# A change to a kernel

A Trainium2 kernel in raw Bass. Each change is traced through the code before it is run; then its result is given, and at the end why.

## The inputs

The reference program's inputs, by name, type and shape:

~~~text
x: float32 [3125, 128]
src: int32 [53125]
dst: int32 [53125]
edge_attr_32: float32 [53125, 32]
L0_gnn_Wq: float32 [128, 128]
L0_gnn_bq: float32 [128]
L0_gnn_Wk: float32 [128, 128]
L0_gnn_bk: float32 [128]
L0_gnn_Wv: float32 [128, 128]
L0_gnn_bv: float32 [128]
L0_gnn_We: float32 [32, 8]
L0_gnn_be: float32 [8]
L0_gnn_Wo: float32 [128, 128]
L0_gnn_bo: float32 [128]
L1_gnn_W: float32 [128, 128]
L1_gnn_b: float32 [128]
~~~

## The kernel

This version passes the check below. Parts that the changes do not touch are left out, as marked.

~~~python
from contextlib import ExitStack
import numpy as np
import concourse.bass as bass
from concourse import mybir
F32 = mybir.dt.float32
BF16 = mybir.dt.bfloat16
F16 = mybir.dt.float16
I32 = mybir.dt.int32
ALU = mybir.AluOpType
ACT = mybir.ActivationFunctionType
AX_X = mybir.AxisListType.X
P = 128
N = 3125
NT = 25
NPAD = NT * P
E = 53125
T = 13
GE = P * T
GROUPS = -(-E // GE)
H = 8
# ... lines 21 to 29 left out
HI, LO = 50, 64
PCH = 5
CH = [(0, 4), (4, 8), (8, 12), (12, 13)]
NCH = len(CH)
TA = CH[2][1]
class Steps:
    def __init__(self, nc, eng, sem, base):
        self.nc, self.eng, self.sem, self.base, self.k = nc, eng, sem, base, 0
    def mark(self, ins):
        self.k += 1
        ins.then_inc(self.sem, 1)
# ... lines 41 to 47 left out
def wait_apart(eng, sem, value, passed):
    if not isinstance(value, int):
        value = eng.to_reg(value)
    eng.wait_ge(*passed)
    eng.wait_ge(sem, value)
NA = 11
# ... lines 54 to 57 left out
ROW0 = [min(max(round((t + 0.5) * P * N / E - W / 2), 0), P - W) for t in range(T)]
BANKS = [(0, 4), (4, 8), (8, 12), (12, 16), (16, 20), (20, 24), (24, NT)]
HALVES = [(0, 4), (4, 7)]
# ... lines 61 to 66 stand in the diff
NN1 = 13
def rsqrt(link, y, v, t, meanwhile=None):
    nc_v = link.nc.vector
# ... lines 70 to 80 left out
def build(nc, x, src_t, dst_t, dst_before, dst_after, dst_first, dst_run, src_run, attr, wqkv, bqkv, we, be, wo, bo, w1t, b1,
          ident_in, iota_in, imj_in, out):
    q_tab = nc.dram_tensor("q_tab", (NPAD, D), F32, kind="Internal").ap()
    kv_tab = nc.dram_tensor("kv_tab", (NPAD, 2 * D), F32, kind="Internal").ap()
    x2_tab = nc.dram_tensor("x2_tab", (NPAD, D + 1), F32, kind="Internal").ap()
    hs_tab = nc.dram_tensor("hs_tab", (NPAD, D), F32, kind="Internal").ap()
    dinv_tab = nc.dram_tensor("dinv_tab", (NPAD, 1), F32, kind="Internal").ap()
# ... lines 88 to 94 stand in the diff
        def pb(name, shape, dt=F32):
            return ctx.enter_context(nc.psum_tensor(name, shape, dt))
        def sem(name):
            return ctx.enter_context(nc.semaphore(name))
        ident = sb("ident", [P, P])
        iota = sb("iota", [P, P])
        imj = sb("imj", [P, P])
# ... lines 102 to 113 left out
        dst_i = sb("dst_i", [P, GROUPS, T], I32)
# ... lines 115 to 119 left out
        base_f = sb("base_f", [P, GROUPS])
# ... lines 121 to 123 left out
        dloc = sb("dloc", [P, GROUPS, T])
        fwd_reset = sb("fwd_reset", [P, GROUPS, T])
        bwd_reset = sb("bwd_reset", [P, GROUPS, T])
        fwd_reset8 = sb("fwd_reset8", [P, GROUPS, H, T])
        bwd_reset8 = sb("bwd_reset8", [P, GROUPS, H, T])
# ... lines 129 to 136 stand in the diff
        oh_hi = sb("oh_hi", [P, 2, HI, T], BF16)
        rep_hi = sb("rep_hi", [P, LO, T], BF16)
        nloc = sb("nloc", [P, GROUPS, T])
# ... lines 140 to 154 left out
        S = sb("S", [P, 2, T, P])
        ST = sb("ST", [P, 2, T, P])
# ... lines 157 to 226 left out
        same_dst, same_src, far_dst, dst_rep, src_rep = [ST[:, 0, i, :] for i in range(5)]
        sc_rep = S[:, 0, 0:H, :]
        sc_seen = S[:, 1, 0:H, :]
# ... lines 230 to 237 left out
        ps_s = [pb(f"ps_s{i}", [P, 512]) for i in range(2)]
# ... lines 239 to 241 left out
        ps_f = pb("ps_f", [P, 512])
# ... lines 243 to 254 left out
        s_line = sem("s_line")
        s_pool0 = sem("s_pool0")
        s_dv0 = sem("s_dv0")
# ... lines 258 to 263 stand in the diff
        s_ber = sem("s_ber")
        s_zero = sem("s_zero")
        s_xn = sem("s_xn")
# ... lines 267 to 278 left out
        s_kv = [[sem(f"s_kv{i}_{c}") for c in range(NCH)] for i in range(2)]
        s_S = sem("s_S")
        s_Sa = sem("s_Sa")
        s_Sab = sem("s_Sab")
        s_nloc = sem("s_nloc")
        s_stp = sem("s_stp")
        s_st = sem("s_st")
        s_qt = sem("s_qt")
# ... lines 287 to 371 left out
        def known(g):
            return isinstance(g, int)
# ... lines 374 to 377 left out
        def _(sp):
# ... lines 379 to 381 left out
            for dst, src in ((wqkv_s[:], wqkv), (bqkv_s[:], bqkv.partition_broadcast(P)), (ident[:], ident_in)):
                sp.dma_start(dst, src).then_inc(s_w, 16)
            for dst, src in ((iota[:], iota_in), (imj[:], imj_in),
                             (dst_i[:].rearrange("p g t -> p (g t)"), dst_t),
                             (src_i[:].rearrange("p g t -> p (g t)"), src_t),
                             (before_i[:], dst_before), (after_i[:], dst_after),
                             (first_i[:], dst_first.partition_broadcast(P)),
# ... lines 389 to 391 left out
                             (bo_s[:], bo), (w1_s[:], w1t), (b1_s[:], b1.partition_broadcast(P))):
# ... lines 393 to 400 left out
                sp.dma_start(node_rows(kv_tab)[:, rows, :], qkv[:, c % 2, :, D:3 * D]).then_inc(s_tab[c % 2], 16)
            sp.wait_ge(s_partrow, 2)
# ... lines 403 to 414 stand in the diff
                sp.dma_start(attr_s[:, b, 0:3, :],
# ... lines 416 to 421 stand in the diff
                sp.dma_start(qwin[:, b, :], q_tab[bass.ds(w, P), :]).then_inc(s_qwin[b], 16)
            def load_nodes(g, b):
                w = base_of(g)
                if not (known(g) and g < 2):
                    wait_apart(sp, s_x2, 2 * g - 2, (s_base, 1))
                sp.dma_start(xwin[:, b, 0:D], x[bass.ds(w, P), :]).then_inc(s_xwin[b], 16)
            def store_nodes(g, b):
                w = base_of(g)
                wait_apart(sp, s_x2, 2 * g + 2, (s_base, 1))
                if not (known(g) and g == 0):
                    wait_apart(sp, s_x2st, 16 * g, (s_base, 1))
                sp.dma_start(x2_tab[bass.ds(w, P), :], x2[:, b, :]).then_inc(s_x2st, 16)
            in_order = orderly(sp, (s_base, 1))
# ... lines 435 to 454 left out
            with sp.Else():
# ... lines 456 to 459 left out
                with sp.Fori(0, TILES) as k:
                    wait_apart(sp, s_e_idx, 2 * k + 2, (s_base, 1))
                    sp.dma_start(e_attr, attr.rearrange("g (t e) p -> (g t) e p", e=EF)[bass.ds(k, 1)]
                                 .rearrange("o e p -> e (o p)")).then_inc(s_e_attr, 16)
                sp.wait_ge(s_e_put[0], 16 * TILES)
                sp.wait_ge(s_e_put[1], 16 * TILES)
                with sp.Fori(0, NT) as n:
                    sp.dma_start(e_old, state_tab[bass.ds(n * P, P), :]).then_inc(s_n_got, 16)
                    sp.dma_start(e_kv[:, 0:D], x[bass.ds(n * P, P), :]).then_inc(s_n_got, 16)
                    wait_apart(sp, s_n_x2, 2 * n + 2, (s_base, 1))
                    sp.dma_start(x2_tab[bass.ds(n * P, P), :], x2[:, 0, :]).then_inc(s_n_put, 16)
                    wait_apart(sp, s_n_put, 16 * n + 16, (s_base, 1))
# ... lines 472 to 482 left out
            def load_window(g, b):
                w = base_of(g)
                if not (known(g) and g < 2):
                    wait_apart(sp, s_y1, g - 1, (s_base, 1))
                sp.dma_start(xwin[:, b, 0:D], x2_tab[bass.ds(w, P), 0:D]).then_inc(s_xw1[b], 16)
                sp.dma_start(xwin[:, b, D:D + 1], dinv_tab[bass.ds(w, P), :]).then_inc(s_xw1[b], 16)
            def store_out(g, b):
                w = base_of(g)
                wait_apart(sp, s_y1, g + 1, (s_base, 1))
                if not (known(g) and g == 0):
                    wait_apart(sp, s_yst, 16 * g, (s_base, 1))
                sp.dma_start(out[bass.ds(w, P), :], y_out[:, b, :]).then_inc(s_yst, 16)
# ... lines 495 to 504 left out
            with sp.Else():
# ... lines 506 to 508 left out
                sp.wait_ge(s_e_put1, 16 * TILES)
                def node_tile(n, rows=P):
                    sp.dma_start(e_old[:, 0:D], sum_tab[bass.ds(n * P, P), :]).then_inc(s_n_got1, 16)
                    sp.dma_start(xwin[:, 0, 0:D], x2_tab[bass.ds(n * P, P), 0:D]).then_inc(s_n_got1, 16)
                    sp.dma_start(xwin[:, 0, D:D + 1], dinv_tab[bass.ds(n * P, P), :]).then_inc(s_n_got1, 16)
                    wait_apart(sp, s_n_y1, n + 1, (s_base, 1))
                    sp.dma_start(out[bass.ds(n * P, rows), :], y_out[0:rows, 0, :]).then_inc(s_n_put1, 16)
                    wait_apart(sp, s_n_put1, 16 * n + 16, (s_base, 1))
# ... lines 517 to 579 left out
        def _(dve):
# ... lines 581 to 590 left out
            def set_idx(g, b, ready):
                V.tensor_copy(idx[:, b, :], src_i[:, g, :] if known(g) else
                              src_i[:, bass.ds(g, 1), :].rearrange("p g t -> p (g t)")).then_inc(ready, 1)
# ... lines 594 to 611 left out
            def norm_tile(i):
                if i >= 4:
                    dve.wait_ge(s_xnT, i - 3)
                V.tensor_scalar(xn[:, i % 4, :], xt[:, i, 0:D], mv[:, i, 0:1], rs_a[:, i:i + 1],
                                ALU.subtract, ALU.mult).then_inc(s_xn, 1)
# ... lines 617 to 628 left out
            GT3 = [P, GROUPS, T]
            c0, c1_, c2_, c3 = 0, GROUPS * (T - 1), GROUPS * T, 2 * GROUPS * T
            c4, c5 = c3 + GROUPS + 2, c3 + GROUPS + 2 + DG * T
            def structure(i):
# ... lines 633 to 635 left out
                if i == 3:
                    pre.mark(V.tensor_scalar(base_f[:], first_f[:], float(N - P), None, ALU.min))
                    pre.mark(V.memset(delta[:, 0:1], 0.0))
                if i == 4:
                    V.tensor_copy(base_i[:], base_f[:]).then_inc(s_base, 1)
                    pre.mark(V.tensor_tensor(delta[:, 1:], base_f[:, 1:], base_f[:, :-1], ALU.subtract))
# ... lines 642 to 648 stand in the diff
                if i == 7:
                    pre.mark(V.tensor_tensor(checks[:, c0:c1_].rearrange("p (g t) -> p g t", g=GROUPS),
                                             dst_i[:, :, 1:], dst_i[:, :, :-1], ALU.is_lt))
                if i == 8:
                    pre.mark(V.tensor_tensor(checks[:, c1_:c2_], dst_i[:, :, 0], before_i[:], ALU.is_lt))
# ... lines 654 to 659 stand in the diff
                if i == 10:
                    pre.mark(V.tensor_scalar(checks[:, c5:].rearrange("p (g t) -> p g t", g=DG), run_row[:], 0.0, None,
                                             ALU.is_lt))
                    pre.mark(V.tensor_scalar(checks[:, c3:c3 + GROUPS], delta[:], float(P), None, ALU.is_gt))
                    pre.mark(V.tensor_scalar(checks[:, c3 + GROUPS:c3 + GROUPS + 1], base_f[:, 0:1], 0.0, None, ALU.is_gt))
                    pre.mark(V.tensor_scalar(checks[:, c3 + GROUPS + 1:c4], base_f[:, GROUPS - 1:], float(N - P), None,
# ... lines 666 to 677 left out
            pre.mark(V.tensor_tensor(ofirst[:], first_f[:], base_f[:], ALU.subtract))
            pre.mark(V.tensor_tensor(part_reset[:, 0, :], dst_i[:, :, T - 1], before_i[:], ALU.not_equal))
            pre.mark(V.tensor_tensor(part_reset[:, 1, :], dst_i[:, :, 0], after_i[:], ALU.not_equal))
            pre.mark(V.tensor_tensor(fwd_reset[:, :, 1:], dst_i[:, :, 1:], dst_i[:, :, :-1], ALU.not_equal))
            pre.mark(V.memset(fwd_reset[:, :, 0:1], 1.0))
            pre.mark(V.tensor_tensor(bwd_reset[:, :, :-1], dst_i[:, :, 1:], dst_i[:, :, :-1], ALU.not_equal))
            pre.mark(V.memset(bwd_reset[:, :, T - 1:T], 1.0))
            pre.mark(V.tensor_tensor(fwd_mask[:], dst_i[:], before_i[:].unsqueeze(2).to_broadcast(GT3), ALU.not_equal))
            pre.then(V.tensor_tensor(bwd_mask[:], dst_i[:], after_i[:].unsqueeze(2).to_broadcast(GT3), ALU.not_equal))
            V.tensor_scalar(nloc[:], dloc[:], -1.0, None, ALU.mult).then_inc(s_nloc, 1)
# ... lines 688 to 692 left out
            def col(tile, g):
                return tile[:, g:g + 1] if known(g) else tile[:, bass.ds(g, 1)]
            def col3(tile, g):
                return (tile[:, g:g + 1, :] if known(g) else tile[:, bass.ds(g, 1), :]).rearrange("p g t -> p (g t)")
            def shift_matrix(g, b, used, ready):
                if not (known(g) and g < 2):
                    dve.wait_ge(used, g - 1)
                V.tensor_scalar(shift[:, b, :], imj[:], col(delta, g), None, ALU.is_equal).then_inc(ready, 1)
# ... lines 701 to 706 stand in the diff
            V.tensor_copy(part_rows[0:GROUPS, :], ps_b[0:GROUPS, 0:P]).then_inc(s_partrow, 1)
            V.tensor_copy(part_rows[GROUPS:, :], ps_b[GROUPS:2 * GROUPS, 0:P][:, ::-1]).then_inc(s_partrow, 1)
            pre.mark(V.tensor_copy(iota_b[:], iota[:]))
            pre.mark(V.tensor_copy(rep_hi[:], iota[:, 0:LO].unsqueeze(2).to_broadcast([P, LO, T])))
# ... lines 711 to 717 left out
            def source_one_hots(g, b, parts=(0, 1)):
                if 0 in parts and not (known(g) and g < 2):
                    dve.wait_ge(s_hist, g - 1)
                for i in parts:
                    oh, part, m = ((oh_hi, hi_f, HI), (oh_lo, lo_f, LO))[i]
                    V.tensor_tensor(oh[:, b], col3(part, g).unsqueeze(1).to_broadcast([P, m, T]),
                                    rep_hi[:, 0:m, :], ALU.is_equal).then_inc(s_oh, 1)
            def add_counts(g):
# ... lines 726 to 728 left out
                V.tensor_tensor(od_s[:], od_s[:], ps_f[0:HI, 3 * D:3 * D + LO], ALU.add).then_inc(s_od, 1)
            def flat(tile):
                return tile[:].rearrange("p h t -> p (h t)")
            def reset8(tile, g):
                return (tile[:, g:g + 1] if known(g) else tile[:, bass.ds(g, 1)]).rearrange("p g h t -> p (g h t)")
            def lines(g):
                return (line[:, g:g + 1, :] if known(g) else line[:, bass.ds(g, 1), :]).rearrange("p g t -> p (g t)")
            def mask8(tile, g):
                return col3(tile, g).unsqueeze(1).to_broadcast([P, H, T])
            def scores(g, b, st, more):
                def product(c):
                    t0, t1 = CH[c]
                    w = t1 - t0
                    dve.wait_ge(s_kv[b][c], 16 * w * ((g - b) // 2 + 1) if known(g) else (g + (2 - b)) * (8 * w))
                    dve.wait_ge(s_qt, NCH * g + c + 1)
# ... lines 744 to 747 left out
                def per_head(c):
                    t0, t1 = CH[c]
                    dve.wait_ge(s_prod, NCH * g + c + 1)
# ... lines 751 to 785 left out
            def scan_partitions_back(g, b, st):
# ... lines 787 to 790 left out
                st.then(V.tensor_tensor(dfac[:], c1[:, b, 0:1], c2[:, 0:1], ALU.subtract))
                V.tensor_scalar(dfac[:], dfac[:], 0.0, None, ALU.min).then_inc(s_dfac, 1)
            def shifted(g, b, st):
                dve.wait_ge(s_cbT, g + 1)
                st.then(V.tensor_tensor(tmp8[:], mask8(bwd_mask, g), p_c2.unsqueeze(2).to_broadcast([P, H, T]), ALU.add))
                st.then(V.tensor_tensor(tmp8[:], bx[:], tmp8[:], ALU.max))
                V.tensor_tensor(z[:], sc[:], tmp8[:], ALU.subtract).then_inc(s_z, 1)
            def factor(g):
                dve.wait_ge(s_fac, g + 1)
                V.scalar_tensor_tensor(out=facd[:], in0=ident[0:H, 0:H], scalar=fac[:], in1=ident[0:H, 0:H],
                                       op0=ALU.mult, op1=ALU.subtract).then_inc(s_facd, 1)
            def weigh(g, b):
                dve.wait_ge(s_p, g + 1)
                w4 = wv[:, :, 0:C].rearrange("p t (h e) -> p t h e", e=DH + 1)
                V.tensor_tensor(w4[:, :, :, 0:DH], kv[:, b, :, D:2 * D].rearrange("p t (h d) -> p t h d", d=DH),
                                w4[:, :, :, DH:DH + 1].to_broadcast([P, T, H, DH]), ALU.mult).then_inc(s_wv, 1)
            def combine(g, b, st, edges, more, next_st):
# ... lines 808 to 810 left out
                if more:
                    shift_matrix(g + 2, b, s_rc, s_S)
                st.sync()
                st.mark(V.tensor_tensor(R[:, b, 0:C].rearrange("p (h e) -> p h e", h=H),
                                        p_rc[:, 0:C].rearrange("p (h e) -> p h e", h=H),
# ... lines 816 to 821 stand in the diff
                    scan_partitions(g + 1, 1 - b, next_st)
                dve.wait_ge(s_R, g + 1)
                r3 = R[:, b, 0:C].rearrange("p (h e) -> p h e", h=H)
                st.mark(V.tensor_scalar(rden[:].unsqueeze(2), r3[:, :, DH:DH + 1], 1e-10, None, ALU.add))
# ... lines 826 to 829 left out
                V.tensor_tensor(agn[:].rearrange("p (h d) -> p h d", h=H), r3[:, :, 0:DH],
                                rden[:].unsqueeze(2).to_broadcast([P, H, DH]), ALU.mult).then_inc(s_agn, 1)
            def new_rows(g, b):
# ... lines 833 to 836 left out
                V.tensor_tensor(x2[:, b, 0:D], ps_f[:, D:2 * D], xwin[:, b, 0:D], ALU.add).then_inc(s_x2, 1)
# ... lines 838 to 842 left out
            def step(g, b, edges=True, nodes=True, more=True, far=True):
                A = Steps(nc, dve, s_dA, NA * g)
                B = Steps(nc, dve, s_dB, NB * (g - 1))
                if edges:
                    scores(g, b, A, more)
                if nodes:
                    combine(g - 1, 1 - b, B, edges, edges and more, A)
                    B.check(NB)
                else:
                    scan_partitions(g, b, A)
# ... lines 853 to 858 stand in the diff
                        set_idx(g + 2, b, s_idx)
                    scan_partitions_back(g, b, A)
                    shifted(g, b, A)
                if nodes:
                    new_rows(g - 1, 1 - b)
                if edges:
# ... lines 865 to 867 left out
                    A.check(NA)
            source_one_hots(0, 0)
            def tile_ids(k, st, idx_ready, rep_ready):
                V.tensor_copy(e_idx[:, 0:1], dst_i[:].rearrange("p g t -> p (g t)")[:, bass.ds(k, 1)]).then_inc(idx_ready, 1)
                V.tensor_copy(e_idx[:, 1:2], src_i[:].rearrange("p g t -> p (g t)")[:, bass.ds(k, 1)]).then_inc(idx_ready, 1)
# ... lines 873 to 876 left out
            def edge_tile(k):
# ... lines 878 to 880 left out
                st.mark(V.tensor_scalar(same_dst, ps_s[0][:, 0:P], e_ids[:, 0:1], None, ALU.is_equal))
                st.then(V.tensor_scalar(same_src, ps_s[0][:, P:2 * P], e_ids[:, 1:2], None, ALU.is_equal))
                st.mark(V.tensor_scalar(far_dst, same_dst, 1.0, -BIG, ALU.subtract, ALU.mult))
# ... lines 884 to 889 left out
                V.tensor_copy(sc_rep, e_sc[:].unsqueeze(2).to_broadcast([P, H, P])).then_inc(s_e_sc, 1)
# ... lines 891 to 896 left out
                V.tensor_tensor(e_exp[:, 0, :], e_old[:, 0:H], e_new[:, 0:H], ALU.subtract).then_inc(s_e_z, 1)
                V.tensor_tensor(e_exp[:, 1, :], e_sc[:], e_new[:, 0:H], ALU.subtract).then_inc(s_e_z, 1)
# ... lines 899 to 902 left out
                V.tensor_copy(w3[:, :, DH:DH + 1], e_exp[:, 1, :].unsqueeze(2)).then_inc(s_e_wv, 1)
                V.tensor_tensor(w3[:, :, 0:DH], e_kv[:, D:2 * D].rearrange("p (h d) -> p h d", h=H),
                                e_exp[:, 1, :].unsqueeze(2).to_broadcast([P, H, DH]), ALU.mult).then_inc(s_e_wv, 1)
# ... lines 906 to 914 left out
            def node_tile(n):
# ... lines 916 to 920 left out
                V.tensor_tensor(agn[:].rearrange("p (h d) -> p h d", h=H), old3[:, :, 0:DH],
                                rden[:].unsqueeze(2).to_broadcast([P, H, DH]), ALU.mult).then_inc(s_n_agn, 1)
                dve.wait_ge(s_n_o, n + 1)
                V.tensor_tensor(x2[:, 0, 0:D], ps_f[:, D:2 * D], e_kv[:, 0:D], ALU.add).then_inc(s_n_x2, 1)
                V.tensor_copy(x2[:, 0, D:D + 1], e_old[:, H + C:SC]).then_inc(s_n_x2, 1)
                st.check(NN)
            def edge_tile1(k):
# ... lines 928 to 930 left out
                V.tensor_scalar(same_dst, ps_s[0][:, 0:P], e_ids[:, 0:1], None, ALU.is_equal).then_inc(s_e_same1, 1)
# ... lines 932 to 936 left out
            def node_tile1(n):
# ... lines 938 to 947 left out
                V.scalar_tensor_tensor(out=y_out[:, 0, :], in0=agn[:], scalar=a_, in1=xwin[:, 0, 0:D],
                                       op0=ALU.mult, op1=ALU.add).then_inc(s_n_y1, 1)
# ... lines 950 to 955 stand in the diff
                    step(2 * n, 0)
                    step(2 * n + 1, 1)
                step(GROUPS - 2, 0, far=False)
                step(GROUPS - 1, 1, more=False, far=False)
                step(GROUPS, 0, edges=False)
            with dve.Else():
                dve.wait_ge(s_Sa, NCH - 1)
# ... lines 963 to 967 left out
                with dve.Fori(0, TILES) as k:
# ... lines 969 to 976 left out
            M_.then(V.tensor_scalar(src_hi, src_hi, ROUND, None, ALU.subtract))
# ... lines 978 to 992 left out
            for i in range(NT):
                if i >= 4:
                    dve.wait_ge(s_xn2T, i - 3)
                V.tensor_scalar(xn[:, i % 4, :], xt[:, i, 0:D], mv[:, i, 0:1], y2[:, 0, i:i + 1],
                                ALU.subtract, ALU.mult).then_inc(s_xn2, 1)
# ... lines 998 to 1029 left out
            def shift1(g, b):
                if not (known(g) and g < 2):
                    dve.wait_ge(s_agg1, g - 1)
                V.tensor_scalar(shift[:, b, :], imj[:], col(delta, g), None, ALU.is_equal).then_inc(s_shift1, 1)
            def run_one_hots(n, t):
                if t == 0 and not (known(n) and n == 0):
                    dve.wait_ge(s_cnt, 2 * n)
                V.tensor_scalar(oh_key(t), iota_key, run_col(src_key, n, t), None, ALU.is_equal).then_inc(s_ohr, 1)
                V.tensor_scalar(oh_node[:, t, :], iota_b[:], run_col(src_hi, n, t), None, ALU.is_equal).then_inc(s_ohr, 1)
# ... lines 1039 to 1073 left out
            def pair(n, j, more=True, far=True):
# ... lines 1075 to 1078 left out
                out_rows(2 * n + 1, 1, more=more, run=n + 2 if far else None)
            with dve.If_eq(in_order, 1):
# ... lines 1081 to 1092 left out
                pair(DG - 1, 1, more=False, far=False)
            with dve.Else():
                V.memset(e_new, 0.0).then_inc(s_e_blank1, 1)
                dve.wait_ge(s_e_init1, 16 * NT)
                with dve.Fori(0, TILES) as k:
# ... lines 1098 to 1101 left out
        def _(act):
            A = nc.scalar
            for i in range(NT):
                act.wait_ge(s_xnT, i + 1)
# ... lines 1106 to 1111 stand in the diff
            def one_hots(g, b, chunks):
                if 0 in chunks and not (known(g) and g < 2):
                    act.wait_ge(s_agg, g - 1)
                for c in chunks:
                    t0, t1 = CH[c]
                    for t in range(t0, t1):
                        A.activation(S[:, b, t, :], iota[:], ACT.Abs, bias=nloc[:, g, t:t + 1] if known(g) else
# ... lines 1119 to 1132 stand in the diff
                    act.wait_ge(s_o, g)
                A.copy(agT[:], ps_f[:, 0:D]).then_inc(s_agT, 1)
            def carry_factor(g):
                act.wait_ge(s_dfac, g + 1)
                A.activation(fac[:], dfac[:], ACT.Exp).then_inc(s_fac, 1)
            def weights(g):
                act.wait_ge(s_z, g + 1)
                if not (known(g) and g == 0):
                    act.wait_ge(s_agg, g)
                A.activation(wv[:, :, 0:C].rearrange("p t (h e) -> p h t e", e=DH + 1)[:, :, :, DH], z[:], ACT.Exp)\
                    .then_inc(s_p, 1)
# ... lines 1144 to 1158 stand in the diff
            for h in range(H):
                A.copy(fwd_reset8[:, :, h, :], fwd_reset[:]).then_inc(s_reset8, 1)
# ... lines 1161 to 1167 stand in the diff
                    step(2 * n + 2, 0)
                step(GROUPS - 1, 1, more=False)
                agg_copy(GROUPS - 1)
            with act.Else():
                with act.Fori(0, TILES) as k:
                    wait_apart(act, s_e_z, 2 * k + 2, (s_reset, 2))
                    A.activation(e_exp[:], e_exp[:], ACT.Exp).then_inc(s_e_exp, 1)
                with act.Fori(0, NT) as n:
                    wait_apart(act, s_n_agTp, n + 1, (s_reset, 2))
                    A.copy(agT[:], ps_f[:, 0:D]).then_inc(s_n_agT, 1)
            for i in range(NT):
# ... lines 1179 to 1181 left out
                A.activation(hT[:, i % 2, :], turned[i % 2][:, 0:D], ACT.Relu).then_inc(s_h2T, 1)
                if i == 0:
                    act.wait_ge(s_dinv, 1)
                A.activation(b1d[:, i, :], b1_s[:], ACT.Copy, scale=dinv_t[:, i:i + 1]).then_inc(s_b1d, 1)
            act.wait_ge(s_nc, 1)
            A.activation(lnv[:], rat[:], ACT.Ln, bias=1.0).then_inc(s_ln, 1)
            def norm_part(g):
                act.wait_ge(s_norm1, g + 1)
                A.activation(th[:], nrm[:], ACT.Tanh).then_inc(s_th1, 1)
            def one_hots1(n, j):
# ... lines 1192 to 1194 left out
                for t0, t1 in CH:
                    for t in range(t0, t1):
                        A.activation(S[:, j, t, :], iota[:], ACT.Abs, bias=nloc[:, g, t:t + 1] if known(g) else
                                     nloc[:, bass.ds(g, 1), t:t + 1].rearrange("p g t -> p (g t)")).then_inc(s_Sab, 1)
                    act.wait_ge(s_Sab, TA * GROUPS + T * n + t1)
                    A.activation(S[:, j, t0:t1, :], S[:, j, t0:t1, :], ACT.Relu, bias=1.0, scale=-1.0).then_inc(s_S1, 1)
# ... lines 1201 to 1208 left out
            with act.If_eq(in_order, 1):
# ... lines 1210 to 1226 left out
                pair(DG - 1, 1, more=False, far=False)
            with act.Else():
                with act.Fori(0, NT) as n:
                    wait_apart(act, s_n_z1, n + 1, (s_reset, 2))
                    A.activation(hsq[:, 0, :], agn[:], ACT.Square, accum_out=ss[:]).then_inc(s_n_ss1, 1)
                    wait_apart(act, s_n_norm1, n + 1, (s_reset, 2))
                    A.activation(th[:], nrm[:], ACT.Tanh).then_inc(s_n_th1, 1)
        @block.tensor
        def _(pe):
            M = nc.tensor
            pe.wait_ge(s_w, 16 * 3)
            def turn_tile(i):
# ... lines 1239 to 1241 left out
                M.transpose(ps_s[i % 2][:, 0:D], xn[:, i % 4, :], ident[:]).then_inc(s_xnT, 1)
            turn_tile(0)
            for i in range(NT):
# ... lines 1245 to 1248 left out
                    pe.wait_ge(s_qkv, i - 1)
                M.matmul(ps_q[i % 2][:, 0:3 * D], hT[:, i % 2, :], wqkv_s[:], start=True, stop=True).then_inc(s_qkvp, 1)
                if i == 15:
# ... lines 1252 to 1271 stand in the diff
                        pe.wait_ge(s_sc, g)
                    M.matmul(p_bias, ones_row[:], be_r[:].rearrange("p t h -> p (t h)"), start=True, stop=False)
                    pe.wait_ge(s_attr[b], 32 * ((g - b) // 2 + 1) if known(g) else (g + (2 - b)) * 16)
                for k in parts:
                    r, w = (P, 4 * H) if k < 3 else (EF, H)
                    mm = M.matmul(p_bias[:, 4 * H * k:4 * H * k + w], attr_s[0:r, b, k, :], we4[0:r, 0:w],
                                  start=False, stop=k == 3)
                if 3 in parts:
                    mm.then_inc(s_bias, 1)
            def query(g, b, chunks):
                if 0 in chunks:
# ... lines 1283 to 1289 stand in the diff
                        mm = M.matmul(ps_q[c % 2][:, (t - t0) * D:(t - t0 + 1) * D], ST[:, b, t, :], qwin[:, b, :],
                                      start=True, stop=True)
# ... lines 1292 to 1297 stand in the diff
                if not (known(g) and g == 0):
                    pe.wait_ge(s_R, g)
                if bias_read:
                    pe.wait_ge(s_sc, g + 2)
                M.matmul(p_rc, shift[:, b, :], R[:, 1 - b, :], start=True, stop=True)
                pe.wait_ge(s_facd, g + 1)
                M.matmul(p_fb, isf[:], facd[:], start=True, stop=True).then_inc(s_rc, 1)
            def step(g, b, edges=True, nodes=True, more=True):
# ... lines 1306 to 1309 left out
                if edges:
# ... lines 1311 to 1313 left out
                    for t in range(T):
                        mm = M.matmul(ps_f[0:HI, 3 * D:3 * D + LO], oh_hi[:, b, :, t], oh_lo[:, b, :, t],
                                      start=(t == 0), stop=(t == T - 1))
                    mm.then_inc(s_hist, 1)
                    pe.wait_ge(s_v1, g + 1)
                    M.transpose(p_v1, f1[:, :, T - 1], ident[:]).then_inc(s_v1T, 1)
                if edges:
                    wait_apart(pe, s_cf, g + 1, (s_part, 1))
                    M.transpose(p_c1, c1[:, b, 0:P], ident[0:H, 0:H]).then_inc(s_cfT, 1)
                if nodes:
# ... lines 1324 to 1335 stand in the diff
                    pe.wait_ge(s_agT, g)
                    if not (known(g) and g == 1):
                        pe.wait_ge(s_x2, 2 * g - 2)
                    M.matmul(ps_f[:, D:2 * D], ones_row[:], bo_s[:], start=True, stop=False)
                    M.matmul(ps_f[:, D:2 * D], agT[:], wo_s[:], start=False, stop=True).then_inc(s_o, 1)
# ... lines 1341 to 1355 stand in the diff
                with pe.Fori(1, GROUPS // 2 - 1) as n:
                    step(2 * n, 0)
                    step(2 * n + 1, 1)
                step(GROUPS - 2, 0)
                step(GROUPS - 1, 1, more=False)
                step(GROUPS, 0, edges=False)
            with pe.Else():
                past = (s_part, 1)
                with pe.Fori(0, TILES) as k:
                    wait_apart(pe, s_e_rep, 2 * k + 2, past)
                    M.transpose(ps_s[0][:, 0:P], dst_rep, ident[:])
                    M.transpose(ps_s[0][:, P:2 * P], src_rep, ident[:]).then_inc(s_e_repT, 1)
                    wait_apart(pe, s_e_attr, 16 * k + 16, past)
                    M.matmul(ps_b[:, 0:H], ones_row[:], be_s[:], start=True, stop=False)
                    M.matmul(ps_b[:, 0:H], e_attr, we4[0:EF, 0:H], start=False, stop=True).then_inc(s_e_bias, 1)
                    wait_apart(pe, s_e_sc, k + 1, past)
                    for h in range(H):
                        mm = M.transpose(ps_q[h // 4][:, h % 4 * P:(h % 4 + 1) * P], sc_rep[:, h, :], ident[:])
                    mm.then_inc(s_e_scT, 1)
                    wait_apart(pe, s_e_wv, 2 * k + 2, past)
                    M.matmul(ps_r[:, 0:C + 1], same_dst, e_wv, start=True, stop=True)
                    M.matmul(ps_r[:, C + 1:C + 2], same_src, e_wv[:, C:C + 1], start=True, stop=True).then_inc(s_e_sum, 1)
                with pe.Fori(0, NT) as n:
                    wait_apart(pe, s_n_agn, n + 1, past)
                    M.transpose(ps_f[:, 0:D], agn[:], ident[:]).then_inc(s_n_agTp, 1)
                    wait_apart(pe, s_n_agT, n + 1, past)
                    M.matmul(ps_f[:, D:2 * D], ones_row[:], bo_s[:], start=True, stop=False)
                    M.matmul(ps_f[:, D:2 * D], agT[:], wo_s[:], start=False, stop=True).then_inc(s_n_o, 1)
            def turn_node(i):
# ... lines 1385 to 1387 left out
                M.transpose(turned[i % 2][:, 0:D], xn[:, i % 4, :], ident[:]).then_inc(s_xn2T, 1)
            turn_node(0)
            for i in range(NT):
# ... lines 1391 to 1393 left out
                M.matmul(h1_of(i), hT[:, i % 2, :], w1_s[:], start=True, stop=True).then_inc(s_h1, 1)
            def count(n):
# ... lines 1396 to 1401 left out
                for k, (i0, i1) in enumerate(HALVES):
                    for t in range(T):
                        if k == 0 and t % 4 == 0:
                            pe.wait_ge(s_ohr, 2 * T * n + 2 * min(t + 4, T))
                        for (h0, h1), bank in zip(BANKS[i0:i1], count_banks[i0:i1]):
                            mm = M.matmul(bank[:, 0:(h1 - h0) * P].rearrange("p (h e) -> p h e", e=P)
                                          [:, :, ROW0[t]:ROW0[t] + W],
                                          oh_node[:, t, :], oh_key(t)[:, h0 * W:h1 * W], start=False, stop=t == T - 1)
                    mm.then_inc(s_cnt, 1)
            def carried(g, b):
                pe.wait_ge(s_shift1, g + 1)
                pe.wait_ge(s_R1, g + 1)
                M.matmul(sum_banks[b][:, 0:D], shift[:, b, :], R[:, 1 - b, 0:D], start=False, stop=True).then_inc(s_agg1, 1)
# ... lines 1415 to 1420 left out
            def gathered_sums(n, j, more=True):
                pe.wait_ge(s_cntc, len(BANKS) * (n + 1) + (1 if more else 0))
                pe.wait_ge(s_S1, NCH * (n + 1))
# ... lines 1424 to 1442 left out
            with pe.Else():
                with pe.Fori(0, TILES) as k:
                    wait_apart(pe, s_e_rep1, 2 * k + 2, past)
                    M.transpose(ps_s[0][:, 0:P], dst_rep, ident[:]).then_inc(s_e_repT1, 1)
                    wait_apart(pe, s_e_same1, k + 1, past)
                    wait_apart(pe, s_e_got1[0], 16 * k + 16, past)
                    M.matmul(ps_r[:, 0:D], same_dst, e_kv[:, 0:D], start=True, stop=True).then_inc(s_e_sum1, 1)
# ... lines 1450 to 1464 left out
    before = np.concatenate([np.full(1, -1, np.int32), runs[:-1, T - 1]]).reshape(GROUPS, P).T
    after = np.concatenate([runs[1:, 0], np.full(1, -1, np.int32)]).reshape(GROUPS, P).T
# ... lines 1467 to 1492 left out
~~~

## The check

Each version is built for the chip and then run in the instruction-level simulator with its race detector on. The run must end, and the outputs must be finite and agree with the reference within bounds. A version can fail by a data race, a semaphore race, a deadlock, NaN or inf, wrong values, a read of memory that it has not written, or a refusal by the build. The simulator fills memory that was never written with NaN and refuses most reads of bytes that still belong to an earlier tile.

## Change 1, to the kernel above

~~~diff
--- before.py
+++ after.py
@@ -61,6 +61,7 @@
 ROUND = 12582912.0
 SC = H + C + 1
 TILES = GROUPS * T
+DQ = 104
 NE = 14
 NN = 2
 NE1 = 1
@@ -88,7 +89,8 @@
     od_tab = nc.dram_tensor("od_tab", (NPAD, 1), F32, kind="Internal").ap()
     state_tab = nc.dram_tensor("state_tab", (NPAD, SC), F32, kind="Internal").ap()
     sum_tab = nc.dram_tensor("sum_tab", (NPAD, D), F32, kind="Internal").ap()
-    line_tab = nc.dram_tensor("line_tab", (2 * GROUPS, P), F32, kind="Internal").ap()
+    line_tab = nc.dram_tensor("line_tab", (2 * GROUPS, P), BF16, kind="Internal").ap()
+    dloc_tab = nc.dram_tensor("dloc_tab", (TILES, P), BF16, kind="Internal").ap()
     with ExitStack() as ctx:
         def sb(name, shape, dt=F32):
             return ctx.enter_context(nc.sbuf_tensor(name, shape, dt))
@@ -129,8 +131,10 @@
         fwd_mask = sb("fwd_mask", [P, GROUPS, T])
         bwd_mask = sb("bwd_mask", [P, GROUPS, T])
         part_reset = sb("part_reset", [P, 2, GROUPS])
-        part_rows = sb("part_rows", [2 * GROUPS, P])
-        line = sb("line", [H, 2 * GROUPS, P])
+        part_rows = sb("part_rows", [2 * GROUPS, P], BF16)
+        line = sb("line", [H, 2 * GROUPS, P], BF16)
+        dloc_rows = sb("dloc_rows", [DQ, TILES // DQ, P], BF16)
+        dloc_b = sb("dloc_b", [P, 2, GE], BF16)
         lo_f = sb("lo_f", [P, GROUPS, T], BF16)
         hi_f = sb("hi_f", [P, GROUPS, T], BF16)
         od_s = sb("od_s", [HI, LO])
@@ -258,6 +262,11 @@
         s_reset = sem("s_reset")
         s_reset8 = sem("s_reset8")
         s_base = sem("s_base")
+        s_dloc = sem("s_dloc")
+        s_dlocT = sem("s_dlocT")
+        s_dlocrow = sem("s_dlocrow")
+        s_dloc_st = sem("s_dloc_st")
+        s_dlocb = [sem(f"s_dlocb{i}") for i in range(2)]
         s_part = sem("s_part")
         s_partT = sem("s_partT")
         s_partrow = sem("s_partrow")
@@ -403,12 +412,20 @@
             sp.dma_start(line_tab, part_rows[:]).then_inc(s_line_st, 16)
             sp.wait_ge(s_line_st, 16)
             sp.dma_start(line[:], line_tab.partition_broadcast(H)).then_inc(s_line, 16)
+            sp.wait_ge(s_dlocrow, 1)
+            sp.dma_start(dloc_tab.rearrange("(c q) p -> q c p", q=DQ), dloc_rows[:]).then_inc(s_dloc_st, 16)
             sp.wait_ge(s_base, 1)
             sp.wait_ge(s_tab[0], 32 * 3)
             sp.wait_ge(s_tab[1], 32 * 2)
+            sp.wait_ge(s_dloc_st, 16)
             def base_of(g):
                 return sp.value_load(base_i[0:1, g:g + 1] if known(g) else base_i[0:1, bass.ds(g, 1)],
                                      min_val=0, max_val=N - P)
+            def load_dloc(g, b):
+                if not (known(g) and g < 2):
+                    wait_apart(sp, s_st, g - 1, (s_base, 1))
+                sp.dma_start(dloc_b[:, b, :], dloc_tab.rearrange("(g t) p -> g (t p)", t=T)[bass.ds(g, 1), :]
+                             .partition_broadcast(P)).then_inc(s_dlocb[b], 16)
             def load_edges(g, b):
                 if not (known(g) and g < 2):
                     wait_apart(sp, s_bias, g - 1, (s_base, 1))
@@ -416,6 +433,7 @@
                              attr[bass.ds(g, 1), 0:3 * P, :].rearrange("o (k p) e -> p (o k) e", p=P)).then_inc(s_attr[b], 16)
                 sp.dma_start(attr_s[0:EF, b, 3, :],
                              attr[bass.ds(g, 1), 3 * P:T * EF, :].rearrange("o p e -> p (o e)")).then_inc(s_attr[b], 16)
+                load_dloc(g, b)
                 w = base_of(g)
                 if not (known(g) and g < 2):
                     wait_apart(sp, s_qt, NCH * (g - 1), (s_base, 1))
@@ -642,7 +660,8 @@
                     pre.mark(V.tensor_tensor(run_row[:], dst_run_i, base_f[:, ::2].unsqueeze(2).to_broadcast([P, DG, T]),
                                              ALU.subtract))
                 if i == 5:
-                    pre.mark(V.tensor_tensor(dloc[:], dst_i[:], base_f[:].unsqueeze(2).to_broadcast(GT3), ALU.subtract))
+                    V.tensor_tensor(dloc[:], dst_i[:], base_f[:].unsqueeze(2).to_broadcast(GT3), ALU.subtract)\
+                        .then_inc(s_dloc, 1)
                 if i == 6:
                     pre.mark(V.tensor_tensor(run_row[:], run_row[:], row0, ALU.subtract))
                     pre.mark(V.tensor_scalar(fwd_mask[:], dst_i[:], float(N), None, ALU.is_lt))
@@ -654,6 +673,7 @@
                     pre.mark(V.tensor_scalar(checks[:, c4:c5].rearrange("p (g t) -> p g t", g=DG), run_row[:], float(W - 1),
                                              None, ALU.is_gt))
                 if i == 9:
+                    dve.wait_ge(s_dloc, 1)
                     pre.mark(V.scalar_tensor_tensor(out=checks[:, c2_:c3].rearrange("p (g t) -> p g t", g=GROUPS),
                                                     in0=dloc[:], scalar=float(P - 1), in1=fwd_mask[:], op0=ALU.is_gt,
                                                     op1=ALU.mult))
@@ -701,6 +721,12 @@
             def edge_one_hots(g, b, ready, t0):
                 V.tensor_tensor(S[:, b, t0:T, :], col3(dloc, g)[:, t0:T].unsqueeze(2).to_broadcast([P, T - t0, P]),
                                 iota[:].unsqueeze(1).to_broadcast([P, T - t0, P]), ALU.is_equal).then_inc(ready, 1)
+            def row_one_hots(g, b):
+                dve.wait_ge(s_dlocb[b], 16 * ((g - b) // 2 + 1) if known(g) else (g + (2 - b)) * 8)
+                if not (known(g) and g < 2):
+                    dve.wait_ge(s_qt, NCH * (g - 1))
+                V.tensor_scalar(ST[:, b].rearrange("p t e -> p (t e)"), dloc_b[:, b, :], imj[:, 0:1], None, ALU.is_equal)\
+                    .then_inc(s_st, 1)
             shift_matrix(0, 0, None, s_S)
             edge_one_hots(0, 0, s_S, TA)
             dve.wait_ge(s_partT, 1)
@@ -816,6 +842,7 @@
                                         fb[:].unsqueeze(2).to_broadcast([P, H, DH + 1]), ALU.mult))
                 if more:
                     edge_one_hots(g + 2, b, s_S, TA)
+                    row_one_hots(g + 2, b)
                 st.sync()
                 V.tensor_tensor(R[:, b, :], R[:, b, :], ps_r[:, 0:C + 1], ALU.add).then_inc(s_R, 1)
                 if edges:
@@ -853,6 +880,7 @@
                     first_row(g, A)
                     shift_matrix(g + 1, 1 - b, s_rc, s_S)
                     edge_one_hots(g + 1, 1 - b, s_S, TA)
+                    row_one_hots(g + 1, 1 - b)
                 if edges:
                     backward(g, b, A)
                     if far:
@@ -950,6 +978,7 @@
                 st.check(NN1)
             in_order = orderly(dve, (s_tab[0], 32))
             with dve.If_eq(in_order, 1):
+                row_one_hots(0, 0)
                 step(0, 0, nodes=False)
                 step(1, 1)
                 with dve.Fori(1, GROUPS // 2 - 1) as n:
@@ -1106,6 +1135,8 @@
                 if i >= 2:
                     act.wait_ge(s_qkvp, i - 1)
                 A.activation(hT[:, i % 2, :], ps_s[i % 2][:, 0:D], ACT.Relu).then_inc(s_hT, 1)
+            act.wait_ge(s_dlocT, TILES // DQ)
+            A.copy(dloc_rows[:].rearrange("q c p -> q (c p)"), ps_f[0:DQ, :]).then_inc(s_dlocrow, 1)
             act.wait_ge(s_in, 16 * 18)
             for t in range(T):
                 A.copy(be_r[:, t, :], be_s[:]).then_inc(s_ber, 1)
@@ -1119,14 +1150,6 @@
                                      nloc[:, bass.ds(g, 1), t:t + 1].rearrange("p g t -> p (g t)")).then_inc(s_Sab, 1)
                     act.wait_ge(s_Sab, TA * g + t1)
                     A.activation(S[:, b, t0:t1, :], S[:, b, t0:t1, :], ACT.Relu, bias=1.0, scale=-1.0).then_inc(s_Sa, 1)
-            def turn_copies(g, b, chunks):
-                if 0 in chunks and not (known(g) and g < 2):
-                    act.wait_ge(s_qt, NCH * (g - 1))
-                for c in chunks:
-                    t0, t1 = CH[c]
-                    w = (t1 - t0) * P
-                    act.wait_ge(s_stp, NCH * g + c + 1)
-                    A.copy(ST[:, b, t0:t1, :].rearrange("p t e -> p (t e)"), ps_s[c % 2][:, 0:w]).then_inc(s_st, 1)
             def agg_copy(g):
                 act.wait_ge(s_agTp, g + 1)
                 if not (known(g) and g == 0):
@@ -1144,15 +1167,12 @@
             def step(g, b, nodes=True, more=True):
                 if more:
                     one_hots(g + 1, 1 - b, (0, 1))
-                    turn_copies(g + 1, 1 - b, (0,))
                 if nodes:
                     agg_copy(g - 1)
                 if more:
                     one_hots(g + 1, 1 - b, (2,))
                 carry_factor(g)
                 weights(g)
-                if more:
-                    turn_copies(g + 1, 1 - b, (1, 2, 3))
             act.wait_ge(s_nloc, 1)
             one_hots(0, 0, (0, 1, 2))
             act.wait_ge(s_reset, 2)
@@ -1161,7 +1181,6 @@
                 A.copy(bwd_reset8[:, :, h, :], bwd_reset[:, :, ::-1]).then_inc(s_reset8, 1)
             in_order = orderly(act, (s_reset, 2))
             with act.If_eq(in_order, 1):
-                turn_copies(0, 0, (0, 1, 2, 3))
                 step(0, 0, nodes=False)
                 with act.Fori(0, GROUPS // 2 - 1) as n:
                     step(2 * n + 1, 1)
@@ -1252,20 +1271,13 @@
                     pe.wait_ge(s_in, 16 * 18)
                     pe.wait_ge(s_faults, 1)
                     M.transpose(ps_b[0:1, 0:P], faults[:], ident[:]).then_inc(s_faultsT, 1)
+                if i == NT - 1:
+                    pe.wait_ge(s_dloc, 1)
+                    for c in range(TILES // DQ):
+                        M.transpose(ps_f[0:DQ, c * P:(c + 1) * P],
+                                    dloc[:].rearrange("p g t -> p (g t)")[:, c * DQ:(c + 1) * DQ], ident[:]).then_inc(s_dlocT, 1)
             pe.wait_ge(s_part, 1)
             M.transpose(ps_b[0:2 * GROUPS, 0:P], part_reset[:].rearrange("p k g -> p (k g)"), ident[:]).then_inc(s_partT, 1)
-            def turn(g, b, chunks):
-                for c in chunks:
-                    t0, t1 = CH[c]
-                    if t1 <= TA:
-                        pe.wait_ge(s_Sa, (NCH - 1) * g + c + 1)
-                    else:
-                        pe.wait_ge(s_S, 2 * g + 2)
-                    if not (known(g) and g == 0 and c < 2):
-                        pe.wait_ge(s_st, NCH * g + c - 1)
-                    for t in range(t0, t1):
-                        mm = M.transpose(ps_s[c % 2][:, (t - t0) * P:(t - t0 + 1) * P], S[:, b, t, :], ident[:])
-                    mm.then_inc(s_stp, 1)
             def bias(g, b, parts):
                 if 0 in parts:
                     if not (known(g) and g == 0):
@@ -1283,7 +1295,8 @@
                     pe.wait_ge(s_qwin[b], 16 * ((g - b) // 2 + 1) if known(g) else (g + (2 - b)) * 8)
                 for c in chunks:
                     t0, t1 = CH[c]
-                    pe.wait_ge(s_st, NCH * g + c + 1)
+                    if c == chunks[0]:
+                        pe.wait_ge(s_st, g + 1)
                     if not (known(g) and g == 0 and c < 2):
                         pe.wait_ge(s_prod, NCH * g + c - 1)
                     for t in range(t0, t1):
@@ -1292,6 +1305,8 @@
                     mm.then_inc(s_qt, 1)
             def window_sums(g, b, bias_read=True):
                 pe.wait_ge(s_wv, g + 1)
+                pe.wait_ge(s_Sa, (NCH - 1) * (g + 1))
+                pe.wait_ge(s_S, 2 * g + 2)
                 for t in range(T):
                     mm = M.matmul(ps_r[:, 0:C + 1], S[:, b, t, :], wv[:, t, :], start=(t == 0), stop=(t == T - 1))
                 mm.then_inc(s_agg, 1)
@@ -1324,12 +1339,8 @@
                     pe.wait_ge(s_agn, g)
                     M.transpose(ps_f[:, 0:D], agn[:], ident[:]).then_inc(s_agTp, 1)
                 if edges:
-                    if more:
-                        turn(g + 1, 1 - b, (0,))
                     pe.wait_ge(s_v2, g + 1)
                     M.transpose(p_v2, bx[:, :, 0], ident[:]).then_inc(s_v2T, 1)
-                    if more:
-                        turn(g + 1, 1 - b, (1,))
                     wait_apart(pe, s_cb, g + 1, (s_part, 1))
                     M.transpose(p_c2, c2[:, 1:P + 1], ident[0:H, 0:H]).then_inc(s_cbT, 1)
                 if nodes:
@@ -1341,15 +1352,13 @@
                 if edges and more:
                     query(g + 1, 1 - b, (0,))
                     bias(g + 1, 1 - b, (0, 1))
-                    turn(g + 1, 1 - b, (2,))
                     query(g + 1, 1 - b, (1,))
-                    turn(g + 1, 1 - b, (3,))
                     bias(g + 1, 1 - b, (2, 3))
             pe.wait_ge(s_ber, T)
+            pe.wait_ge(s_dlocrow, 1)
             in_order = orderly(pe, (s_part, 1))
             with pe.If_eq(in_order, 1):
                 bias(0, 0, (0, 1, 2, 3))
-                turn(0, 0, (0, 1, 2, 3))
                 query(0, 0, (0, 1))
                 step(0, 0, nodes=False)
                 step(1, 1)
~~~

### Trace

1. The hunks, in order.
- `DQ = 104`.
- `line_tab` becomes BF16; new DRAM `dloc_tab` (TILES, P) BF16.
- `part_rows`, `line` become BF16; new `dloc_rows` [104, 4, 128], `dloc_b` [P, 2, GE].
- New semaphores `s_dloc`, `s_dlocT`, `s_dlocrow`, `s_dloc_st`, `s_dlocb[0..1]`.
- SP stores `dloc_rows` to `dloc_tab`; new `load_dloc`.
- `load_edges` calls `load_dloc(g, b)`.
- DVE: the `dloc` write increments `s_dloc` instead of `pre`.
- DVE waits `s_dloc` at `i == 9`.
- New `row_one_hots`, which writes `ST[:, b]` and increments `s_st`.
- It is called in `combine`, in `step` without nodes, and before `step(0, 0)` (three hunks).
- ACT copies `ps_f[0:DQ, :]` to `dloc_rows`.
- ACT `turn_copies` and its calls go (three hunks).
- PE transposes `dloc` into `ps_f`; `turn` goes.
- `query` waits `s_st >= g + 1`.
- `window_sums` waits `s_Sa`, `s_S`.
- `turn` calls go (two hunks); PE waits `s_dlocrow`.

2. Shapes. GE = 1664, GROUPS = ceil(53125/1664) = 32, TILES = 416 = 4 × 104. Four transposes, input [128, 104], output [104, 128], fill columns 0..511 of `ps_f`, one bank. Row c·104+q of `dloc_tab` is tile (g t), as `"(c q) p -> q c p"` says. `"(g t) p -> g (t p)"` gives 1664 values in the order of `ST`'s `(t e)`. All DMAs are BF16 to BF16, so SP needs no cast. `dloc_b` adds 2 × 1664 × 2 = 6656 bytes, `dloc_rows` 1024; `line` falls from 32768 to 16384, `part_rows` by 256. SBUF shrinks. Eight more... corrected: six semaphores are added (four plus two) and none removed; the full list is left out.

3. Is `dloc` ordered for all readers? PE waits `s_dloc` before the transposes, DVE at `i == 9`. The later DVE readers (`nloc`, `edge_one_hots`) follow that wait on the same queue. `pre` counts its own marks, so one mark fewer shifts nothing. The write needs `base_f` from `i == 3`; the sync at lines 633 to 635 is left out and unchanged. Can PE at `i == 24` wait for ever? It already waits `s_faults` at `i == 15`, which comes from checks that read `dloc`, so `s_dloc` is 1 by then.

4. `ps_f`. ACT reads after `s_dlocT >= 4`. PE waits `s_dlocrow >= 1` before its `If`, so every later PE write to `ps_f` (among them the histogram, the `agn` transpose and the `new_rows` matmuls) follows the copy. DVE reads of `ps_f` follow those writes through `s_hist`, `s_o`. No printed line uses `ps_f` earlier. Does SP's `s_dlocrow` wait close a cycle? ACT reaches the copy after its NT loop, which needs only `s_xnT`, `s_qkvp`; SP has issued the table stores before it reaches its `s_dlocrow` wait. No cycle.

5. Values. The Trainium skill, "VectorE: DVE Perf Modes", gives FP32 as the internal compute type, so the BF16 input is compared in fp32 with the pointer scalar. `dloc` values 0..127 are exact in BF16; larger ones round to values of at least 128 and negatives stay negative, so neither matches. The old `ST[p, t, e]` was 1 where `dloc[e, t] == p`. The new one is 1 where `dloc[e, t] == imj[p, 0]`. The contents of `imj_in` are left out. `shift` must have `shift[i, j] = 1` where old row i = new row j + delta, with delta ≥ 0 and partition i the contraction index; `imj == delta` then requires `imj[i, j] = i − j`, so `imj[p, 0] = p`. The values agree. `part_rows` holds 0/1 flags on the printed lines, exact in BF16; lines 688 to 692, which may scale them, and the scans that read `line` are left out.

6. `s_st` counts. One increment per group: group 0 before `step(0)`, group 1 in `step(0)`, and `step(g)` calls `combine(g − 1, 1 − b)`, which builds group g+1 in slot 1−b. `step(30)` builds group 31; `step(31)` has `more=False`. Total 32; `query(31)` waits 32. The wait stands only for `chunks[0]`; later chunks of the same call follow it. `s_dlocb[b]`: g=0 → 16, g=1 → 16, g=2 → 32, g=31 → 256; the register form (31+1)·8 = 256 and (2+2)·8 = 32 agree.

7. Reuse of `dloc_b[:, b]`: `load_dloc(g)` waits `s_st >= g − 1`, the read by group g−2. For g=2 this is 1, for g=31 it is 30. One DMA per slot is in flight on `s_dlocb[b]`, as the Trainium skill, "DMA: Bandwidth & Descriptors", asks. `dloc_tab` is read only after `s_dloc_st >= 16`. Reuse of `ST[:, b]`: `s_qt >= 4(g − 1)` covers all four query chunks of group g−2.

8. Deadlock in the loop? `row_one_hots(g+1)` in DVE `step(g)` needs `s_qt >= 4g`; `scores(g)` has already waited for 4g+4. It also needs `load_dloc(g+1)`, which needs `s_st >= g` (previous step) and, just ahead of it, `s_bias >= g`, bias of group g−1, long done. The `s_qt >= 4g` wait in `load_edges(g+1)` comes after `load_dloc`. The earlier call `load_edges(g)` waited `s_qt >= 4(g−1)`, also met. The SP call order (lines 435 to 454) is left out; `store_nodes(g−1)` needs `s_x2 >= 2g`, made after `row_one_hots(g+1)`, so it must follow `load_edges(g+1)`. The old ACT path left `query(g+1)` needing `qwin` only at the end of PE `step(g)`, after `s_o`; the printed lines do not fix this order, and no cycle is shown.

9. Waits removed with `turn`: `s_Sa`, `s_S`, `s_st`. `window_sums(g)` now waits `s_Sa >= 3(g+1)` and `s_S >= 2g+2`, the same final values; `shift[:, b]` of group g is covered by the second, since `s_S` counts shift then one-hots per group. ACT builds `one_hots(g+1)` in its `step(g)`, ahead of `weights(g+1)`, so the wait is met. Overwrite of `S[:, b]` stays behind `s_agg >= g − 1`. Removed with `turn_copies`: `s_qt` (moved to DVE) and `s_stp`. `ps_s` is no longer used in the loop. The `s_st` wait also ordered PE's later `ps_s` writes after ACT reads that no longer exist; the first-phase reads are covered through `s_dlocrow`.

10. Semaphore races. Outside the `Else` branch, `s_st`, `s_dloc`, `s_dlocrow`, `s_dlocT` each have one incrementing engine. The new DVE wait on `s_dlocb` sits directly after `edge_one_hots`, an engine instruction. In `row_one_hots` two waits with register values stand back to back without `wait_apart`; `product` has the same pair, and what `wait_apart` guards against is not printed. In the `Else` branch `ST` and `S` views are written by DVE as before, and SP's new waits are met on both branches. Second-phase uses of `ST`, if any, lie after `new_rows(31)`, which follows PE's last query in queue order through `s_o`.

11. Weighing. No printed line shows an unordered access, a wrong count or an illegal operand. The riskiest new access is the refill of `dloc_b[:, b, :]`, closed by `wait_apart(sp, s_st, g - 1, ...)`, and its read, closed by the `s_dlocb[b]` wait. The remaining risks are the unseen SP order, the BF16 `line` in the scans, and the semaphore total. The forecast is a pass.

Verdict before the run: it passes the check (chance of passing: 75 in 100).

### Result

The version passed the check. It also gave the right result on a Trainium2 chip.

## Why change 1 passed

A near version failed with a data race:

~~~text
PsumBankConflict: PSUM bank conflict (core 0): Activation READ(ps_f) and the earlier PE WRITE(ps_f) both use PSUM bank 7, partitions 0-31, and nothing orders them: the earlier instruction is PE instruction #55 and engine Activation is only synchronized with PE instructions through #52.
Prior Instruction I-5063 :  PE Matmult out=[dt.float32@ps_f_set+384:[[512, 104], [1, 128]]] in=[dt.float32@ident_set:[[128, 128], [1, 128]], dt.float32@dloc_set+312:[[416, 128], [1, 104]]] start_tensor_calc=True stop_tensor_calc=True is_transpose=True tile_size=(128, 128) tile_position=(0, 0)  update:S[s_dlocT]++1
[cut]
~~~

From that version to this one:

~~~diff
--- before.py
+++ after.py
@@ -413,5 +413,5 @@
             sp.wait_ge(s_line_st, 16)
             sp.dma_start(line[:], line_tab.partition_broadcast(H)).then_inc(s_line, 16)
-            sp.wait_ge(s_dlocrow, TILES // DQ)
+            sp.wait_ge(s_dlocrow, 1)
             sp.dma_start(dloc_tab.rearrange("(c q) p -> q c p", q=DQ), dloc_rows[:]).then_inc(s_dloc_st, 16)
             sp.wait_ge(s_base, 1)
@@ -1136,7 +1136,6 @@
                     act.wait_ge(s_qkvp, i - 1)
                 A.activation(hT[:, i % 2, :], ps_s[i % 2][:, 0:D], ACT.Relu).then_inc(s_hT, 1)
-            for c in range(TILES // DQ):
-                act.wait_ge(s_dlocT, c + 1)
-                A.copy(dloc_rows[:, c, :], ps_f[0:DQ, c * P:(c + 1) * P]).then_inc(s_dlocrow, 1)
+            act.wait_ge(s_dlocT, TILES // DQ)
+            A.copy(dloc_rows[:].rearrange("q c p -> q (c p)"), ps_f[0:DQ, :]).then_inc(s_dlocrow, 1)
             act.wait_ge(s_in, 16 * 18)
             for t in range(T):
@@ -1357,5 +1356,5 @@
                     bias(g + 1, 1 - b, (2, 3))
             pe.wait_ge(s_ber, T)
-            pe.wait_ge(s_dlocrow, TILES // DQ)
+            pe.wait_ge(s_dlocrow, 1)
             in_order = orderly(pe, (s_part, 1))
             with pe.If_eq(in_order, 1):
~~~

The most fragile place is the new staging of `dloc` through `ps_f`. Four transposes write 104 partitions × 128 columns each, and 4 × 128 = 512 fp32 columns is one 2 KiB bank. The rule comes from the Trainium skill, "PSUM — Partial Sum Buffer": two engines on one bank × quadrant collide even at different addresses, so the guard goes by bank, not by column. The message applies the same rule.

`act.wait_ge(s_dlocT, TILES // DQ)` holds the single copy of `ps_f[0:DQ, :]` until all four transposes have completed. On the other side, `pe.wait_ge(s_dlocrow, 1)` keeps PE's later `ps_f` writes behind that copy.

The near version waited `s_dlocT >= c + 1` and copied one column block at a time. The message names I-5063, which writes `ps_f_set+384` from `dloc_set+312`; that is c = 3 (3 × 128, 3 × 104), PE #55. ACT was synchronized only through #52, three instructions earlier, which matches the c = 0 transpose. The read is cut from the message; it is likely the c = 0 copy of columns 0 to 127. The columns are disjoint, but both accesses are in bank 7. By the skill page this pair would raise `PSUM_COLLISION` on a chip if they overlapped; no chip run of the near version is shown.

The trace in hindsight. Step 4 decided it: "ACT reads after `s_dlocT >= 4`" and PE's wait on `s_dlocrow`, though it did not state the bank rule. Step 11 ranked the `dloc_b` refill as riskiest; the near version broke at the `ps_f` copy.

Step 8 is false in "`s_st >= g` (previous step)": `row_one_hots(k)` brings `s_st` to k + 1 in `step(k - 1)`, so the value g is reached in `step(g - 2)`. The wait is met earlier, and the conclusion stands.

Step 10 is too broad in saying that the wait on `s_dlocb` sits directly after `edge_one_hots`: that holds for the calls in `combine` and `step`, but `row_one_hots(0, 0)` is the first line inside `with dve.If_eq(in_order, 1):`.

Steps 3, 5 and 8 rested on left-out lines: the `pre` sync, `imj_in` and the scans over `line`, and the SP call order. The pass settles these, along with the BF16 `line` and the semaphore total.

To carry over. When a change packs several PE outputs into one PSUM bank for another engine to copy out, check that the reader's wait counts every write into that bank × quadrant, not only the write of the columns it reads, and that PE's next write there waits for the copy.
